# Start-up order of loads and projections, PSUM bank rotation for the first group's row maxima, later V bias add, and retuned schedule constants

A Trainium2 kernel in raw Bass, reviewed for correctness before it was run.

## The reference

~~~python
import numpy as np
import jax
import jax.numpy as jnp
def _softmax(x, axis=-1):
    return jax.nn.softmax(x, axis=axis)
def _gelu(x):
    return jax.nn.gelu(x, approximate=True)
def _silu(x):
    return jax.nn.silu(x)
def _sigmoid(x):
    return jax.nn.sigmoid(x)
def _layernorm(x, axis=-1, eps=1e-05):
    m = jnp.mean(x, axis=axis, keepdims=True)
    v = jnp.var(x, axis=axis, keepdims=True)
    return (x - m) / jnp.sqrt(v + eps)
def _scatter_add(tgt, idx, src, axis=0):
    return tgt.at[idx].add(src)
def _segment_sum(src, seg, n):
    return jax.ops.segment_sum(src, seg, n)
kernel_name = 'mk_seq_postln_d1_jaxref_r8_e9314e'
def setup_inputs(seed: int=0):
    np.random.seed(seed)
    _w = jnp.asarray
    def _L0_attn_setup():
        import jax, jax.numpy as jnp
        import numpy as np
        CHUNK = 64
        HEADS = 16
        def _chunk_mask(T, cs):
            idx = jnp.arange(T)
            blk = idx // cs * cs
            qb = blk[:, None]
            kb = blk[None, :]
            masked = (qb >= kb) & (idx[None, :] - idx[:, None] - 2 * (kb - qb) >= 1)
            return masked
        key = jax.random.key(seed)
        ks = jax.random.split(key, 6)
        B, T, C = (2, 256, 128)
        w = 0.02
        return {'x': jax.random.normal(ks[0], (B, T, C), jnp.float32), 'Wq': jax.random.normal(ks[1], (C, C), jnp.float32) * w, 'bq': jnp.zeros((C,), jnp.float32), 'Wk': jax.random.normal(ks[2], (C, C), jnp.float32) * w, 'bk': jnp.zeros((C,), jnp.float32), 'Wv': jax.random.normal(ks[3], (C, C), jnp.float32) * w, 'bv': jnp.zeros((C,), jnp.float32), 'Wo': jax.random.normal(ks[4], (C, C), jnp.float32) * w, 'bo': jnp.zeros((C,), jnp.float32), 'attn_scale': jnp.full((1,), 1.0 / np.sqrt(C // HEADS), jnp.float32)}
    _L0_attn_in = _L0_attn_setup()
    def _L0_ffn_setup():
        import jax, jax.numpy as jnp
        import numpy as np
        H = 128
        I = 64
        E = 32
        TOP_K = 6
        N_GROUP = 8
        TOPK_GROUP = 4
        SCALE = 2.5
        N_SHARED = 2
        SI = I * N_SHARED
        B, S = (2, 128)
        key = jax.random.key(seed)
        ks = jax.random.split(key, 8)
        x = jax.random.normal(ks[0], (B, S, H), jnp.float32)
        gate_weight = jax.random.normal(ks[1], (E, H), jnp.float32) * 0.02
        e_score_correction_bias = jax.random.normal(ks[2], (E,), jnp.float32) * 0.01
        experts_gate_up = jax.random.normal(ks[3], (E, 2 * I, H), jnp.float32) * 0.02
        experts_down = jax.random.normal(ks[4], (E, H, I), jnp.float32) * 0.02
        shared_gate_w = jax.random.normal(ks[5], (SI, H), jnp.float32) * 0.02
        shared_up_w = jax.random.normal(ks[6], (SI, H), jnp.float32) * 0.02
        shared_down_w = jax.random.normal(ks[7], (H, SI), jnp.float32) * 0.02
        return {'x': x, 'gate_weight': gate_weight, 'e_score_correction_bias': e_score_correction_bias, 'experts_gate_up': experts_gate_up, 'experts_down': experts_down, 'shared_gate_w': shared_gate_w, 'shared_up_w': shared_up_w, 'shared_down_w': shared_down_w}
    _L0_ffn_in = _L0_ffn_setup()
    _d = {'L0_attn_x': _L0_attn_in['x'], 'L0_attn_Wq': _L0_attn_in['Wq'], 'L0_attn_bq': _L0_attn_in['bq'], 'L0_attn_Wk': _L0_attn_in['Wk'], 'L0_attn_bk': _L0_attn_in['bk'], 'L0_attn_Wv': _L0_attn_in['Wv'], 'L0_attn_bv': _L0_attn_in['bv'], 'L0_attn_Wo': _L0_attn_in['Wo'], 'L0_attn_bo': _L0_attn_in['bo'], 'L0_attn_attn_scale': _L0_attn_in['attn_scale'], 'L0_ffn_gate_weight': _L0_ffn_in['gate_weight'], 'L0_ffn_e_score_correction_bias': _L0_ffn_in['e_score_correction_bias'], 'L0_ffn_experts_gate_up': _L0_ffn_in['experts_gate_up'], 'L0_ffn_experts_down': _L0_ffn_in['experts_down'], 'L0_ffn_shared_gate_w': _L0_ffn_in['shared_gate_w'], 'L0_ffn_shared_up_w': _L0_ffn_in['shared_up_w'], 'L0_ffn_shared_down_w': _L0_ffn_in['shared_down_w']}
    _x0 = _d['L0_attn_x']
    _d['L0_attn_x'] = jax.random.normal(jax.random.fold_in(jax.random.key(seed), 1), (2, 1024, 128), dtype=_x0.dtype)
    del _x0
    return _d
def reference(L0_attn_x, L0_attn_Wq, L0_attn_bq, L0_attn_Wk, L0_attn_bk, L0_attn_Wv, L0_attn_bv, L0_attn_Wo, L0_attn_bo, L0_attn_attn_scale, L0_ffn_gate_weight, L0_ffn_e_score_correction_bias, L0_ffn_experts_gate_up, L0_ffn_experts_down, L0_ffn_shared_gate_w, L0_ffn_shared_up_w, L0_ffn_shared_down_w):
    def _L0_attn_ref(x, Wq, bq, Wk, bk, Wv, bv, Wo, bo, attn_scale):
        import jax, jax.numpy as jnp
        import numpy as np
        CHUNK = 64
        HEADS = 16
        def _chunk_mask(T, cs):
            idx = jnp.arange(T)
            blk = idx // cs * cs
            qb = blk[:, None]
            kb = blk[None, :]
            masked = (qb >= kb) & (idx[None, :] - idx[:, None] - 2 * (kb - qb) >= 1)
            return masked
        B, T, C = x.shape
        H = HEADS
        D = C // H
        q = (x @ Wq.T + bq).reshape(B, T, H, D)
        k = (x @ Wk.T + bk).reshape(B, T, H, D)
        v = (x @ Wv.T + bv).reshape(B, T, H, D)
        scores = jnp.einsum('bqhd,bkhd->bhqk', q, k) * attn_scale[0]
        mask = _chunk_mask(T, CHUNK)
        scores = jnp.where(mask[None, None], -jnp.inf, scores)
        attn = jax.nn.softmax(scores, axis=-1)
        out = jnp.einsum('bhqk,bkhd->bqhd', attn, v).reshape(B, T, C)
        return out @ Wo.T + bo
    def _L0_ffn_ref(x, gate_weight, e_score_correction_bias, experts_gate_up, experts_down, shared_gate_w, shared_up_w, shared_down_w):
        import jax, jax.numpy as jnp
        import numpy as np
        H = 128
        I = 64
        E = 32
        TOP_K = 6
        N_GROUP = 8
        TOPK_GROUP = 4
        SCALE = 2.5
        N_SHARED = 2
        SI = I * N_SHARED
        B, S = (2, 128)
        b, s, h = x.shape
        xf = x.reshape(-1, h)
        T = xf.shape[0]
        logits = xf.astype(jnp.float32) @ gate_weight.astype(jnp.float32).T
        scores = jax.nn.sigmoid(logits)
        sfc = scores + e_score_correction_bias[None, :]
        gs = E // N_GROUP
        group_scores = sfc.reshape(T, N_GROUP, gs).max(axis=-1)
        _, gidx = jax.lax.top_k(group_scores, TOPK_GROUP)
        gmask = jnp.zeros((T, N_GROUP), bool).at[jnp.arange(T)[:, None], gidx].set(True)
        smask = jnp.repeat(gmask, gs, axis=1)
        masked = jnp.where(smask, sfc, 0.0)
        _, topk_idx = jax.lax.top_k(masked, TOP_K)
        tw = jnp.take_along_axis(scores, topk_idx, axis=1)
        tw = tw / (tw.sum(-1, keepdims=True) + 1e-20)
        tw = (tw * SCALE).astype(xf.dtype)
        combine = jnp.zeros((T, E), xf.dtype).at[jnp.arange(T)[:, None], topk_idx].add(tw)
        def expert_step(acc, inp):
            gu, dn, c = inp
            g = xf @ gu[:I].T
            u = xf @ gu[I:].T
            o = jax.nn.silu(g) * u @ dn.T
            return (acc + c[:, None] * o, None)
        routed, _ = jax.lax.scan(expert_step, jnp.zeros_like(xf), (experts_gate_up, experts_down, combine.T))
        sh = jax.nn.silu(xf @ shared_gate_w.T) * (xf @ shared_up_w.T)
        shared_out = sh @ shared_down_w.T
        return (routed + shared_out).reshape(b, s, h)
    x = L0_attn_x
    x = _layernorm(x + _L0_attn_ref(x, L0_attn_Wq, L0_attn_bq, L0_attn_Wk, L0_attn_bk, L0_attn_Wv, L0_attn_bv, L0_attn_Wo, L0_attn_bo, L0_attn_attn_scale), axis=-1)
    x = _layernorm(x + _L0_ffn_ref(x, L0_ffn_gate_weight, L0_ffn_e_score_correction_bias, L0_ffn_experts_gate_up, L0_ffn_experts_down, L0_ffn_shared_gate_w, L0_ffn_shared_up_w, L0_ffn_shared_down_w), axis=-1)
    return x
_drawn_inputs = setup_inputs
def setup_inputs(seed=0):
    import zlib
    import numpy as np
    out = dict(_drawn_inputs(seed))
    spreads = {'L0_attn_bq': (0.0, 0.8),
     'L0_attn_bk': (0.0, 0.8),
     'L0_attn_bv': (0.0, 0.384),
     'L0_attn_bo': (0.0, 0.1)}
    factors = {'L0_attn_Wq': 8.0,
     'L0_attn_Wk': 8.0,
     'L0_attn_Wv': 8.0,
     'L0_ffn_gate_weight': 8.0,
     'L0_ffn_e_score_correction_bias': 8.0,
     'L0_ffn_experts_gate_up': 8.0,
     'L0_ffn_experts_down': 8.0,
     'L0_ffn_shared_gate_w': 8.0,
     'L0_ffn_shared_up_w': 8.0,
     'L0_ffn_shared_down_w': 8.0}
    for name, (base, spread) in spreads.items():
        noise = np.random.default_rng([zlib.crc32(name.encode()), seed]).standard_normal(out[name].shape)
        drawn = base * np.exp(spread * noise) if base else spread * noise
        out[name] = jnp.asarray(drawn.astype(out[name].dtype))
    for name, factor in factors.items():
        out[name] = (out[name] * factor).astype(out[name].dtype)
    return out
~~~

## The kernel before

This version passed the check below.

Parts that the change does not touch are left out, as marked.

~~~python
import concourse.bass as bass
from concourse import mybir
from concourse.alu_op_type import AluOpType as ALU
from contextlib import ExitStack
P = 128
B, T, C = 2, 1024, 128
HEADS, D = 16, 8
CHUNK = 64
E, I, TOP_K = 32, 64, 6
N_GROUP, TOPK_GROUP = 8, 4
ROUTE_SCALE = 2.5
EPS = 1e-5
BANK = 512
NTOK = B * T
NT = NTOK // P
NC = NTOK // BANK
KT = T // P
HG = 4
GPB = HEADS // HG
NG = B * GPB
STRIP = P // HG
NS = 3
NPAIR = E // 2
WIDE_G = N_GROUP + 8 - TOPK_GROUP
WIDE_E = E + 8 - TOP_K
NU = NPAIR + 1
ROWS_QK = 48
MROW = 96
K_MAX = 72
K_EXP = MROW + 3
ONES = float.fromhex("0x1.007f000000000p+0")
# ... lines 32 to 54 left out
MAXU, EXPU = max_units(), exp_units()
NM = len(MAXU) + 1
NE = len(EXPU)
EXPS_UP_TO = {kt: sum(u[0] >= kt for u in EXPU) for kt in range(KT)}
PIECE = 256
PIECES = [(kt, c0) for kt in range(KT - 1, -1, -1) for c0 in range(0, P * (kt + 1), PIECE)]
NV = len(PIECES)
PIECES_UP_TO = {kt: sum(p[0] >= kt for p in PIECES) for kt in range(KT)}
UPPER_DONE = PIECES_UP_TO[KT // 2]
QUAD = 4
TAIL = ([("out", 0, t) for t in range(QUAD)] + [("turn", 0, 0), ("proj", 0, 0)]
        + [("out", 1, t) for t in range(QUAD)] + [("turn", 1, 0), ("x1T", 0, 0), ("proj", 1, 0), ("logit", 0, 0),
                                                  ("x1T", 1, 0), ("logit", 1, 0), ("comb", 1, 0)])
TAIL_AT = dict(zip([*range(14), 18, 20, 31], range(len(TAIL))))
NORM_AT = (7, 14)
ROUTER_AT = 22
LAST = -3e38
def attention_order():
    ev, mm, vv = ([(g, n) for g in range(NG) for n in range(k)] for k in (NE, NM, NV))
    hop, rows_latency, load = 200, 4500, 6000
    LEAD = 1.7
    t = act = dve = tail_ready = 0.0
    e_done, x_done, m_done, v_done = {}, {}, {}, {}
    copied = {(-1, 0): 0.0, (-1, 1): 0.0}
    act_todo, pe_order, act_order, masks_before = [], [], [], []
    tt = [(0, n) for n in range(len(TAIL))]
    i = {"e": 0, "m": 0, "v": 0, "t": 0}
    lag = {"out": 800, "turn": 900, "proj": 1100, "x1T": 1500, "logit": 700, "comb": 0}
    streams = {"e": ev, "m": mm, "v": vv, "t": tt}
    def run_act(until):
        nonlocal act
        while act_todo:
            what, g, n, ready, cost = min(act_todo, key=lambda a: max(a[3], act))
            start = max(ready, act)
            if start > until:
                return
            act_todo.remove((what, g, n, ready, cost))
            act = start + cost
            act_order.append((what, g, n))
            {"x": x_done, "c": copied, "t": {}}[what][g, n] = act + hop
    def ready_e():
# ... lines 96 to 100 left out
        if order >= 2:
            pg, pk = (order - 2) // KT, KT - 1 - (order - 2) % KT
            out = max(out, v_done.get((pg, PIECES_UP_TO[pk] - 1), 1e18) - 300)
        return out
    def ready_m():
        k = i["m"]
        g, n = mm[k]
        if k / NM - i["e"] / NE > LEAD and i["e"] < len(ev):
            return 1e18
        out = m_done.get(mm[k - 2], 1e18) if k >= 2 else 0
        if n == NM - 1:
            out = max(out, m_done[g, n - 1] + 5 * hop)
        if g >= NS:
            out = max(out, e_done.get((g - NS, NE - 1), 1e18) + load)
        return out
    def ready_v():
        g, n = vv[i["v"]]
        kt, c0 = PIECES[n]
        out = x_done.get((g, EXPS_UP_TO[kt] - 1), 1e18) + (1600 if n + 1 == PIECES_UP_TO[kt] else 0)
        if kt == KT - 1:
            out = max(out, copied.get((g - 1, c0 // BANK), 1e18))
        return out
    def ready_t():
        return tail_ready if i["m"] == len(mm) else 1e18
    while any(i[k] < len(s) for k, s in streams.items()):
        run_act(t)
        ready = [(f(), rank, k) for rank, (k, f, s) in enumerate(
            (("t", ready_t, tt), ("m", ready_m, mm), ("e", ready_e, ev), ("v", ready_v, vv))) if i[k] < len(s)]
        now = [c for c in ready if c[0] <= t]
        if not now and act_todo and min(c[0] for c in ready) > min(max(a[3], act) for a in act_todo):
            run_act(min(max(a[3], act) for a in act_todo))
            continue
        when, _, k = min(now, key=lambda c: c[1]) if now else min(ready)
        t = max(t, when)
        if k == "e":
# ... lines 136 to 179 left out
def build(nc, a, out):
    f32, bf16, f32r = mybir.dt.float32, mybir.dt.bfloat16, mybir.dt.float32r
    u32 = mybir.dt.uint32
    ACT, AX = mybir.ActivationFunctionType, mybir.AxisListType
    ctx = ExitStack()
    with ctx:
        def sb(name, shape, dt):
            return ctx.enter_context(nc.sbuf_tensor(name, shape, dt))
        def sem(name):
            return ctx.enter_context(nc.semaphore(name))
# ... lines 190 to 213 left out
        with ExitStack() as early:
            def first(name, shape, dt):
                return early.enter_context(nc.sbuf_tensor(name, shape, dt))
# ... lines 217 to 230 left out
        def piece_of(n):
            at[0] += n
            return work[:, at[0] - n:at[0]]
        sc, sfc, comb, ex = (piece_of(KT * E) for _ in range(4))
        cres = piece_of(KT * E)
        gs, g_rest = (piece_of(KT * WIDE_G).rearrange("p (t g) -> p t g", g=WIDE_G) for _ in range(2))
        msk, rest = (piece_of(KT * WIDE_E).rearrange("p (t e) -> p t e", e=WIDE_E) for _ in range(2))
        keep = piece_of(KT * N_GROUP).rearrange("p (t g) -> p t g", g=N_GROUP)
        g8, m8 = (piece_of(KT * 8).rearrange("p (t k) -> p t k", k=8) for _ in range(2))
        cpart = rows_k[:, NS - 1, 0:KT * 3 * E].rearrange("p (t h e) -> p t h e", h=3, e=E)
        combT = rows_q[0:3 * E, NS - 1, 0:NTOK]
        sel = rows_q[0:3 * E, NS - 1, NTOK:NTOK + NPAIR * P]
        ps = ctx.enter_context(nc.psum_tensor("ps", [P, 8 * BANK], f32))
        def bank(n, cols=BANK, at=0):
            return ps[:, n * BANK + at:n * BANK + at + cols]
        s_w = sem("s_w")
        s_xt = [sem(f"s_xt{n}") for n in range(NC)]
        s_c = sem("s_c")
        s_c2 = sem("s_c2")
        s_mw = sem("s_mw")
        s_gw = [sem("s_gw0"), sem("s_gw1")]
        s_bqs = sem("s_bqs")
        s_pj = sem("s_pj")
        s_q32 = sem("s_q32")
        s_split = sem("s_split")
        s_parts = sem("s_parts")
        s_scr = [sem("s_scr0"), sem("s_scr1")]
        s_vp = sem("s_vp")
        s_v = sem("s_v")
        s_zero0 = sem("s_zero0")
        s_zero = sem("s_zero")
# ... lines 262 to 279 left out
            sem(n) for n in ("s_g", "s_u", "s_cb", "s_sg", "s_au", "s_hh", "s_hhi", "s_hlo", "s_dn", "s_mo", "s_t4", "s_y4"))
        s_y, s_xb, s_gl, s_mk, s_lk = sem("s_y"), sem("s_xb"), sem("s_gl"), sem("s_mk"), sem("s_lk")
        s_out = [sem("s_out0"), sem("s_out1")]
        s_tc = [sem("s_tc6"), sem("s_tc7")]
        scr = a["scratch"]
        def pairs(i):
            return i - i // NU
        def wait_read(eng, i):
            if i % NU < NPAIR:
                eng.wait_ge(s_au, pairs(i + 1))
            else:
                eng.wait_ge(s_hh, i + 1)
        ACC, BACK = 6, 7
        BACK_AT = {33: 0, 38: 1, 55: 2}
        SUM_AT = {at + 2: n for at, n in BACK_AT.items()}
        ROOT_AT = {NORM_AT[0] + 1: (2, 2 * QUAD), NORM_AT[1] + 1: (3, 3 * QUAD),
                   **{at + 2: (4 + n, QUAD * n) for at, n in SUM_AT.items()}, NC * NU: (7, 3 * QUAD)}
        def tail_bank(b, k):
            which = k % 2 if b == 0 else 1
            return s_tc[which], bank(6 + which)
        def tail_count(b, k):
            return k // 2 + 1 if b == 0 else len(TAIL) // 2 + k + 1
        def wait_step(eng, b, k):
            eng.wait_ge(tail_bank(b, k)[0], tail_count(b, k))
        pe_order, act_order, masks_before, _ = attention_order()
        block = ctx.enter_context(nc.Block())
        @block.sync
        def _(sp):
            sp.dma_start(wq[:, :], a["wqT"]).then_inc(s_w, 16)
            sp.dma_start(wk[:, :], a["wkT"]).then_inc(s_w, 16)
            sp.dma_start(bq[:, :], a["bq"]).then_inc(s_w, 16)
            sp.dma_start(bk[:, :], a["bk"]).then_inc(s_w, 16)
            sp.dma_start(scale[:, :], a["attn_scale"].to_broadcast([P, 1])).then_inc(s_w, 16)
            for n in range(NC):
                sp.dma_start(xT[:, n * BANK:(n + 1) * BANK], a["xT"][:, n * BANK:(n + 1) * BANK]).then_inc(s_xt[n], 16)
            sp.dma_start(wv[:, :], a["wvT"]).then_inc(s_c, 16)
            sp.dma_start(bvb[:, :], a["bv"].to_broadcast([P, C])).then_inc(s_c, 16)
            sp.dma_start(identb[:, :], a["ident_bf16"]).then_inc(s_c, 16)
            sp.dma_start(mask_qk[:, :], a["mask_qk"]).then_inc(s_c, 16)
            sp.dma_start(ident[:, :], a["ident"]).then_inc(s_c, 16)
            def load_rows(g):
                if g == GPB:
                    sp.wait_ge(s_scr[1], 16 * NC)
                b, r = g // GPB, slice((g % GPB) * STRIP, (g % GPB + 1) * STRIP)
                s = g % NS
                for which, dst, reps in ((0, rows_q, None), (1, rows_k, 3)):
                    part = scr[which, b, :, r, :].rearrange("h (d j) t -> h d (j t)", d=D)
                    if reps is None:
                        spans = ((0, 24, part), (24, 16, part[0:2]), (40, 8, part[0]))
                    else:
                        spans = ((0, 24, part[0:1].to_broadcast([3, D, HG * T])),
                                 (24, 16, part[1:2].to_broadcast([2, D, HG * T])), (40, 8, part[2]))
                    for at, n, src in spans:
                        sp.dma_start(dst[at:at + n, s, :], src).then_inc(s_rows[s], 16)
            for n in range(2 * NC):
                q_or_k, n4 = n % 2, n // 2
# ... lines 336 to 339 left out
                if n == NC - 1:
                    sp.wait_ge(s_scr[0], 16 * NC)
                    sp.wait_ge(s_zero0, 3)
                    load_rows(0)
# ... lines 344 to 347 left out
            sp.dma_start(wo[:, :], a["woT"]).then_inc(s_c2, 16)
            sp.dma_start(bob[:, :], a["bo"].to_broadcast([P, C])).then_inc(s_c2, 16)
            sp.dma_start(gate_w[:, :], a["gateT"]).then_inc(s_c2, 16)
            sp.dma_start(ebias[:, :], a["ebias"].to_broadcast([P, E])).then_inc(s_c2, 16)
            def load_unit(u):
                if u >= 2:
# ... lines 354 to 361 left out
            for g in range(NG):
# ... lines 363 to 370 left out
                if g == NG - 2:
                    sp.wait_ge(s_st, NE * (NG - 2))
                    sp.dma_start(sel, a["sel"]).then_inc(s_mw, 16)
            for n in range(NC):
# ... lines 375 to 377 left out
            for s in range(2):
                sp.wait_ge(s_out[s], 16 * NC // 2)
        @block.gpsimd
        def _(pool):
            for s in range(1, NS):
                pool.memset(rows_q[0:MROW, s, :].bitcast(f32), 0.0).then_inc(s_zero, 1)
                pool.memset(rows_k[0:MROW, s, :].bitcast(f32), 0.0).then_inc(s_zero, 1)
                pool.wait_ge(s_zero, 3 * s - 1)
                pool.memset(rows_k[MROW:P, s, :].bitcast(f32), ONES).then_inc(s_zero, 1)
                pool.wait_ge(s_zero, 3 * s)
            pool.memset(half[:, :], -0.5).then_inc(s_hf, 1)
# ... lines 389 to 392 left out
            def values(g):
                pool.wait_ge(s_v, 2 * (g // GPB + 1))
                if g >= 2:
                    pool.wait_ge(s_pv, NV * (g - 1))
                c0 = (g % GPB) * STRIP
                src = V[:, (g // GPB) * KT:(g // GPB + 1) * KT, c0:c0 + STRIP]
                pool.tensor_copy(Vg[:, g % 2, :, :, 0:D],
                                 src.rearrange("p k (j d) -> p k j d", d=D)).then_inc(s_vg, 1)
                pool.wait_ge(s_vg, g + 1)
            def mask(g, kt):
                pool.wait_ge(s_ex, NE * g + EXPS_UP_TO[kt])
                v = probs[:, (KT - 1 - kt) % 2, :].rearrange("p (j t) -> p j t", j=HG)
                first_chunk = v[0:CHUNK, :, kt * P:(kt + 1) * P].rearrange("p j (c t) -> p j c t", c=2)
                second_chunk = v[CHUNK:P, :, kt * P + CHUNK:(kt + 1) * P]
                pool.affine_select(out=first_chunk, in_=first_chunk, compare_op=ALU.is_ge, fill=0.0, base=0,
                                   pattern=[[0, HG], [-2 * P, 2], [1, CHUNK]], channel_multiplier=-1).then_inc(s_mk, 1)
                n = 2 * (KT * g + KT - 1 - kt)
                pool.wait_ge(s_mk, n + 1)
                pool.affine_select(out=second_chunk, in_=second_chunk, compare_op=ALU.is_ge, fill=0.0, base=0,
                                   pattern=[[0, HG], [1, CHUNK]], channel_multiplier=-1).then_inc(s_mk, 1)
                pool.wait_ge(s_mk, n + 2)
            def split_unit(u):
# ... lines 415 to 418 left out
                pool.wait_ge(s_gs, 2 * u + 2)
            def root(n, at, k):
                pool.wait_ge(s_ve, n + 1)
                pool.tensor_tensor(rstd[:, at:at + k], ve[:, at:at + k], half[:, at:at + k], ALU.pow).then_inc(s_rs, 1)
                pool.wait_ge(s_rs, n + 1)
            values(0)
            pool.wait_ge(s_c2, 16 * 5)
            pool.tensor_tensor(x[:, :, :], x[:, :, :], bob[:, :].unsqueeze(1).to_broadcast([P, NT, C]),
                               ALU.add).then_inc(s_xb, 1)
            pool.wait_ge(s_xb, 1)
            u = 0
# ... lines 430 to 440 left out
            def low_part(i):
                pool.wait_ge(s_hhi, i + 1)
                if i >= 2:
                    pool.wait_ge(s_dn, i - 1)
                pool.tensor_tensor(hlo[:, i % 2, :], hh[:, i % 2, :], hhi[:, i % 2, :], ALU.subtract).then_inc(s_hlo, 1)
            for i in range(NC * NU):
                if i in ROOT_AT:
                    n, at_ = ROOT_AT[i]
                    root(n, at_, QUAD)
                low_part(i)
            root(*ROOT_AT[NC * NU], QUAD)
        @block.scalar
        def _(act):
            act.wait_ge(s_w, 80)
            act.activation(bqs[:, :], bq[:, :], ACT.Copy, scale=scale[:, 0:1]).then_inc(s_bqs, 1)
            act.wait_ge(s_bqs, 1)
            for n in range(2 * NC):
                act.wait_ge(s_pj, n + 1)
                if n >= 2:
                    act.wait_ge(s_parts, n - 1)
                how = dict(scale=scale[:, 0:1], bias=bqs[:, 0:1]) if n % 2 == 0 else dict(bias=bk[:, 0:1])
                act.activation(q32[:, n % 2, :], bank(n % 2), ACT.Identity, **how).then_inc(s_q32, 1)
                act.activation(parts[:, n, 0, :], bank(n % 2), ACT.Identity, **how).then_inc(s_q32, 1)
            def exponentials(g, n):
                kt, j, per, stride = EXPU[n]
                cols = P * (kt + 1)
                act.wait_ge(s_st, NE * g + n + 1)
                if KT * g + KT - 1 - kt >= 2:
                    pg, pk = (g, kt + 2) if kt + 2 < KT else (g - 1, kt + 2 - KT)
                    act.wait_ge(s_pv, NV * pg + PIECES_UP_TO[pk])
                src = ps[:, (n % 2) * 2 * BANK:(n % 2 + 1) * 2 * BANK]
                if per > 1:
                    src = src[:, 0:per * stride].rearrange("p (j n) -> p j n", j=per)[:, :, 0:cols]
                    dst = probs[:, (KT - 1 - kt) % 2, :].rearrange("p (j n) -> p j n", j=HG)[:, j:j + per, 0:cols]
                else:
                    src = src[:, 0:cols]
                    dst = probs[:, (KT - 1 - kt) % 2, j * T:j * T + cols]
                act.activation(dst, src, ACT.Exp).then_inc(s_ex, 1)
            def copy_output(g, h):
                act.wait_ge(s_pv, NV * g + (UPPER_DONE if h else NV))
                act.copy(oT[:, g, h * BANK:(h + 1) * BANK], bank(4 + h)).then_inc(s_ea[h], 1)
            def tail_step(b, k):
                kind, q, _ = TAIL[k]
                n, (o, src) = 2 * b + q, tail_bank(b, k)
                if kind == "turn":
                    act.wait_ge(s_t2, n + 1)
                    act.copy(attT[:, :], src).then_inc(o, 1)
                elif kind == "x1T":
                    act.wait_ge(s_t3, n + 1)
                    if n == 0:
                        act.wait_ge(s_vg, NG)
                    act.copy(x1hi[:, n * BANK:(n + 1) * BANK], src).then_inc(s_hi, 1)
                elif kind == "logit":
                    act.wait_ge(s_lg, n + 1)
                    if n == 2:
                        act.wait_ge(s_cp, 1)
                    act.activation(ex[:, q * QUAD * E:(q + 1) * QUAD * E], src[:, 0:QUAD * E], ACT.Exp,
                                   scale=-1.0).then_inc(o, 1)
                elif kind == "comb":
                    act.wait_ge(s_ct, b + 1)
                    act.copy(combT[:, b * T:(b + 1) * T], src[0:3 * E, :].bitcast(bf16)).then_inc(s_cT, 1)
            for kind, g, n in act_order:
                if kind == "x":
# ... lines 504 to 508 left out
            def expert_sum(n):
                act.wait_ge(s_dn, NU * (n + 1))
                if n >= 2:
                    act.wait_ge(s_t4, n - 1)
                act.copy(moT[:, n % 2, :], bank(ACC)).then_inc(s_mo, 1)
            def high_part(i):
                act.wait_ge(s_hh, i + 1)
# ... lines 516 to 518 left out
            for i in range(NC * NU + 1):
# ... lines 520 to 523 left out
                if i < NC * NU:
                    act.wait_ge(s_g, i + 1)
                    if i >= 2:
                        wait_read(act, i - 2)
                    act.activation(sg[:, i % 2, :], bank(i % 2), ACT.Silu).then_inc(s_sg, 1)
                if i >= 1:
                    high_part(i - 1)
            expert_sum(NC - 1)
        @block.vector
        def _(dve):
            dve.memset(rows_q[0:MROW, 0, :].bitcast(f32), 0.0).then_inc(s_zero0, 1)
            dve.memset(rows_k[0:MROW, 0, :].bitcast(f32), 0.0).then_inc(s_zero0, 1)
            dve.memset(rows_k[MROW:P, 0, :].bitcast(f32), ONES).then_inc(s_zero0, 1)
            for n in range(2 * NC):
                s = n % 2
                dve.wait_ge(s_q32, 2 * n + 2)
                dve.tensor_tensor(r32[:, s, :], q32[:, s, :], parts[:, n, 0, :], ALU.subtract).then_inc(s_split, 1)
                dve.wait_ge(s_split, 2 * n + 1)
                dve.tensor_copy(parts[:, n, 1, :], r32[:, s, :]).then_inc(s_split, 1)
                dve.wait_ge(s_split, 2 * n + 2)
                dve.tensor_tensor(parts[:, n, 2, :], r32[:, s, :], parts[:, n, 1, :], ALU.subtract).then_inc(s_parts, 1)
            for n in range(NC):
                dve.wait_ge(s_vp, n + 1)
                dve.tensor_tensor(V[:, 4 * n:4 * n + 4, :], bank(2 + n % 2).rearrange("p (t c) -> p t c", c=C),
                                  bvb[:, :].unsqueeze(1).to_broadcast([P, 4, C]), ALU.add).then_inc(s_v, 1)
            def maxima(g):
                for n, (cells, m, part) in enumerate(MAXU):
                    j, qt = cells[0][:2]
                    per = len(cells)
                    dve.wait_ge(s_sm, NM * g + n + 1)
                    src = bank(6 + n % 2, per * m).rearrange("p (j m) -> p j m", j=per)
                    dve.tensor_reduce(mx[:, part, j:j + per, qt], src, AX.X, ALU.max).then_inc(s_mxd, 1)
                wide = KT - BANK // P
                dve.wait_ge(s_mxd, (NM - 1) * (g + 1))
                dve.tensor_tensor(mx[:, 0, :, 0:wide], mx[:, 0, :, 0:wide], mx[:, 1, :, 0:wide],
                                  ALU.max).then_inc(s_mxc, 1)
                if g >= 1:
                    dve.wait_ge(s_mrow[(g - 1) % NS], 48 * ((g - 1) // NS + 1))
                top = bank(6, P)[0:HG * KT, :]
                dve.wait_ge(s_sm, NM * (g + 1))
                dve.tensor_scalar(mh[:, 0, :], top, -1.0, None, ALU.mult).then_inc(s_mc, 1)
                dve.wait_ge(s_mc, 3 * g + 1)
                dve.scalar_tensor_tensor(mr[:, :], top, -1.0, mh[:, 0, :], ALU.mult, ALU.subtract).then_inc(s_mc, 1)
                dve.wait_ge(s_mc, 3 * g + 2)
                dve.tensor_copy(mh[:, 1, :], mr[:, :]).then_inc(s_mc, 1)
                dve.wait_ge(s_mc, 3 * g + 3)
                dve.tensor_tensor(mh[:, 2, :], mr[:, :], mh[:, 1, :], ALU.subtract).then_inc(s_mh, 1)
            for g in range(NG):
                maxima(g)
            dve.wait_ge(s_c2, 16 * 5)
            dve.tensor_copy(gate_hi[:, :], gate_w[:, :]).then_inc(s_gl, 1)
            dve.wait_ge(s_gl, 1)
            dve.tensor_tensor(gate_lo[:, :], gate_w[:, :], gate_hi[:, :], ALU.subtract).then_inc(s_gl, 1)
            dve.wait_ge(s_xb, 1)
            count = [0]
            def link(*steps):
                if count[0]:
                    dve.wait_ge(s_lk, count[0])
                for step in steps:
                    step().then_inc(s_lk, 1)
                count[0] += len(steps)
            def output(b, k):
                _, q, i = TAIL[k]
                t, (done, src) = KT * b + QUAD * q + i, tail_bank(b, k)
                o = src.rearrange("p (h e) -> p h e", e=STRIP)
                dve.wait_ge(s_t1, t + 1)
# ... lines 590 to 593 left out
                if t == 0:
                    dve.wait_ge(s_v, NC)
                dve.tensor_tensor(att[:, i * C:(i + 1) * C].rearrange("p (h d) -> p h d", d=D), o[:, :, 0:D],
                                  rec[:, t % 2, :].unsqueeze(2).to_broadcast([P, HEADS, D]),
                                  ALU.mult).then_inc(done, 1)
            def residual(b, k):
                n, (done, src) = 2 * b + TAIL[k][1], tail_bank(b, k)
                dve.wait_ge(s_wo, n + 1)
                quad = x[:, QUAD * n:QUAD * (n + 1), :]
                dve.tensor_tensor(quad, src.rearrange("p (t c) -> p t c", c=C), quad, ALU.add).then_inc(done, 1)
            def statistics(b, k):
                n, (done, _) = 2 * b + TAIL[k][1], tail_bank(b, k)
# ... lines 606 to 608 left out
            def aggregate(n, before):
# ... lines 610 to 613 left out
                quad = slice(QUAD * n, QUAD * (n + 1))
                dve.tensor_scalar(ve[:, quad], mv[:, quad, 1], EPS, None, ALU.add).then_inc(s_ve, 1)
            def first_norm(n, before):
                dve.wait_ge(s_rs, before + 1)
# ... lines 618 to 620 left out
            def x1_low(b, k):
                n, (done, src) = 2 * b + TAIL[k][1], tail_bank(b, k)
                dve.wait_ge(s_hi, n + 1)
                cols = slice(n * BANK, (n + 1) * BANK)
                dve.tensor_tensor(x1lo[:, cols], src, x1hi[:, cols], ALU.subtract).then_inc(done, 1)
            sc3, sfc3, comb3, cres3 = (v.rearrange("p (t e) -> p t e", e=E) for v in (sc, sfc, comb, cres))
            per = E // N_GROUP
            by_token = [P, KT, E]
            def router(b, n):
# ... lines 630 to 672 left out
                elif n == 10:
                    link(lambda: dve.tensor_copy(cpart[:, :, 1, :], cres3))
                    dve.wait_ge(s_lk, count[0])
                    dve.tensor_tensor(cpart[:, :, 2, :], cres3, cpart[:, :, 1, :], ALU.subtract).then_inc(s_cp, 1)
            def tail(b, at):
                k = TAIL_AT.get(at - 1)
                if k is not None and TAIL[k][0] == "out":
# ... lines 680 to 697 left out
            def second_sum(n):
# ... lines 699 to 701 left out
                dve.tensor_tensor(yy[:, n % 2, :, :], bank(BACK).rearrange("p (t c) -> p t c", c=C),
                                  x[:, QUAD * n:QUAD * (n + 1), :], ALU.add).then_inc(s_y4, 1)
            def second_norm(n, step):
                if step == 0:
# ... lines 706 to 717 left out
            for i in range(NC * NU):
# ... lines 719 to 727 left out
                    dve.wait_ge(s_hlo, i - 1)
                if u < NPAIR:
                    dve.tensor_tensor(au[:, i % 2, :], bank(2 + i % 2), sg[:, i % 2, :], ALU.mult).then_inc(s_au, 1)
                    dve.wait_ge(s_au, pairs(i + 1))
                    dve.wait_ge(s_cb, pairs(i + 1))
                    dve.tensor_tensor(hh[:, i % 2, :], bank(4 + i % 2), au[:, i % 2, :], ALU.mult).then_inc(s_hh, 1)
                else:
                    dve.tensor_tensor(hh[:, i % 2, :], bank(2 + i % 2), sg[:, i % 2, :], ALU.mult).then_inc(s_hh, 1)
            for step in (0, 1, 2, 4):
                second_norm(NC - 1, step)
        @block.tensor
        def _(pe):
            pe.wait_ge(s_w, 80)
            for n in range(2 * NC):
                if n % 2 == 0:
                    pe.wait_ge(s_xt[n // 2], 16)
                if n >= 2:
                    pe.wait_ge(s_q32, 2 * (n - 1))
                n4 = n // 2
                pe.matmul(bank(n % 2), (wq, wk)[n % 2][:, :], xT[:, n4 * BANK:(n4 + 1) * BANK],
                          start=True, stop=True).then_inc(s_pj, 1)
            pe.wait_ge(s_c, 16 * 5)
            for n in range(NC):
                if n >= 2:
                    pe.wait_ge(s_v, n - 1)
                for t in range(4):
                    tt = 4 * n + t
                    mm = pe.matmul(bank(2 + n % 2, P, t * P), xT[:, tt * P:(tt + 1) * P], wv[:, :],
                                   start=True, stop=True)
                mm.then_inc(s_vp, 1)
            def max_unit(g, n):
                s = g % NS
                if n == 0:
                    pe.wait_ge(s_rows[s], 96 * (g // NS + 1))
                if n >= 2:
                    pe.wait_ge(s_mxd, (NM - 1) * g + n - 1)
                elif g >= 1 and n == 1:
                    pe.wait_ge(s_mxd, (NM - 1) * g)
                elif g >= 1:
                    pe.wait_ge(s_mc, 3 * g - 1)
                if n == NM - 1:
                    pe.wait_ge(s_mxc, g + 1)
                    pe.transpose(bank(6, P)[0:HG * KT, :], mx[:, 0, :, :].rearrange("p j q -> p (j q)"),
                                 ident[:, :]).then_inc(s_sm, 1)
                    return
                cells, _, part = MAXU[n]
                for j, qt, k0, m, at in cells:
                    q = rows_q[0:K_MAX, s, j * T + qt * P:j * T + (qt + 1) * P]
                    mm = pe.matmul(bank(6 + n % 2, m, at), q, rows_k[0:K_MAX, s, j * T + k0:j * T + k0 + m],
                                   start=True, stop=part == 1)
                    if part == 0:
                        mm = pe.matmul(bank(6 + n % 2, P, at), identb[:, :], mask_qk[:, :], start=False, stop=True)
                mm.then_inc(s_sm, 1)
            def exp_unit(g, n):
                s = g % NS
                kt, j0, per, stride = EXPU[n]
                if n == 0:
                    pe.wait_ge(s_rows[s], 96 * (g // NS + 1))
                    pe.wait_ge(s_mrow[s], 48 * (g // NS + 1))
                if NE * g + n >= 2:
                    pe.wait_ge(s_ex, NE * g + n - 1)
                cols = P * (kt + 1)
                for a_ in range(per):
                    j = j0 + a_
                    base = (n % 2) * 2 * BANK + a_ * stride
                    k = rows_k[0:K_EXP, s, j * T + kt * P:j * T + (kt + 1) * P]
                    for c0 in range(0, cols, BANK):
                        m = min(BANK, cols - c0)
                        mm = pe.matmul(ps[:, base + c0:base + c0 + m], k, rows_q[0:K_EXP, s, j * T + c0:j * T + c0 + m],
                                       start=True, stop=True)
                mm.then_inc(s_st, 1)
            def values(g, n):
                kt, c0 = PIECES[n]
                if kt == KT - 1:
                    pe.wait_ge(s_vg, g + 1)
                    if g >= 1:
                        pe.wait_ge(s_ea[c0 // BANK], g)
                pe.wait_ge(s_ex, NE * g + EXPS_UP_TO[kt])
                if n + 1 == PIECES_UP_TO[kt]:
                    pe.wait_ge(s_mk, 2 * (KT * g + KT - kt))
                m = min(PIECE, P * (kt + 1) - c0)
                for j in range(HG):
                    mm = pe.matmul(ps[STRIP * j:STRIP * (j + 1), 4 * BANK + c0:4 * BANK + c0 + m],
                                   Vg[:, g % 2, kt, j, :], probs[:, (KT - 1 - kt) % 2, j * T + c0:j * T + c0 + m],
                                   start=kt == KT - 1 and c0 % BANK == 0, stop=n + 1 in (UPPER_DONE, NV),
                                   tile_position=(0, STRIP * j), skip_group_check=True)
                mm.then_inc(s_pv, 1)
            def tail_step(b, k):
                kind, q, i = TAIL[k]
                n, (done, dst) = 2 * b + q, tail_bank(b, k)
                if b == 0 and k < 2:
                    pe.wait_ge(*((s_mc, 3 * NG - 1) if k == 0 else (s_mxd, (NM - 1) * NG)))
                else:
                    pe.wait_ge(done, tail_count(b, k) - 1)
                if kind == "out":
                    if q == 0 and i == 0:
                        for h in range(2):
                            pe.wait_ge(s_ea[h], GPB * (b + 1))
                    t = QUAD * q + i
                    for g in range(GPB):
                        mm = pe.transpose(dst[:, g * P:(g + 1) * P], oT[:, b * GPB + g, t * P:(t + 1) * P], ident[:, :])
                    mm.then_inc(s_t1, 1)
                elif kind == "turn":
                    last = TAIL.index(("out", q, QUAD - 1))
                    wait_step(pe, b, last)
                    wait_step(pe, b, last - 1)
                    for t in range(QUAD):
                        mm = pe.transpose(dst[:, t * P:(t + 1) * P], att[:, t * C:(t + 1) * C], ident[:, :])
                    mm.then_inc(s_t2, 1)
                elif kind == "proj":
                    wait_step(pe, b, TAIL.index(("turn", q, 0)))
                    for t in range(QUAD):
                        mm = pe.matmul(dst[:, t * P:(t + 1) * P], attT[:, t * P:(t + 1) * P], wo[:, :],
                                       start=True, stop=True)
                    mm.then_inc(s_wo, 1)
                elif kind == "x1T":
                    pe.wait_ge(s_x1, QUAD * (n + 1))
                    for t in range(QUAD):
                        mm = pe.transpose(dst[:, t * P:(t + 1) * P], x[:, QUAD * n + t, :], ident[:, :])
                    mm.then_inc(s_t3, 1)
                elif kind == "logit":
                    wait_step(pe, b, TAIL.index(("x1T", q, 0)))
                    pe.wait_ge(s_gl, 2)
                    for t in range(QUAD):
# ... lines 852 to 855 left out
                        mm = pe.matmul(o, x1lo[:, cols], gate_hi[:, :], start=False, stop=True)
                    mm.then_inc(s_lg, 1)
                else:
                    pe.wait_ge(s_cp, b + 1)
                    for t in range(KT):
                        mm = pe.transpose(dst.bitcast(bf16)[0:3 * E, t * P:(t + 1) * P],
                                          cpart[:, t, :, :].rearrange("p h e -> p (h e)"), identb[:, :])
                    mm.then_inc(s_ct, 1)
            for kind, g, n in pe_order:
                if kind == "e":
# ... lines 866 to 872 left out
            def up(i):
                n, u = i // NU, i % NU
                cols = slice(n * BANK, (n + 1) * BANK)
                for half_, dst, ready in ((0, bank(i % 2), s_g), (1, bank(2 + i % 2), s_u)):
# ... lines 877 to 882 left out
                    pe.matmul(dst, w_hi[:, u, w], x1lo[:, cols], start=False, stop=False)
                    pe.matmul(dst, w_lo[:, u, w], x1hi[:, cols], start=False, stop=True).then_inc(ready, 1)
                if u < NPAIR:
                    if i >= 2:
# ... lines 887 to 889 left out
                    pe.matmul(bank(4 + i % 2), sel[:, u * P:(u + 1) * P], combT[:, cols],
                              start=True, stop=True).then_inc(s_cb, 1)
            def down(i):
                n, u = i // NU, i % NU
# ... lines 894 to 898 left out
                pe.matmul(bank(ACC), w_lo[:, u, w], hhi[:, i % 2, :], start=False, stop=False)
                pe.matmul(bank(ACC), w_hi[:, u, w], hlo[:, i % 2, :], start=False, stop=u == NU - 1).then_inc(s_dn, 1)
            def back(n):
                pe.wait_ge(s_mo, n + 1)
                pe.wait_ge(*((s_y4, n) if n else (s_cT, 2)))
                for t in range(QUAD):
                    mm = pe.transpose(bank(BACK, P, t * P), moT[:, n % 2, t * P:(t + 1) * P], ident[:, :])
                mm.then_inc(s_t4, 1)
            pe.wait_ge(s_gs, 2 * NU)
            pe.wait_ge(s_mw, 16)
            for h in range(2):
                pe.wait_ge(s_ea[h], NG)
            for i in range(NC * NU + 2):
                if i < NC * NU:
# ... lines 913 to 920 left out
def kernel(**inputs):
# ... lines 922 to 954 left out
    for name, array in arrays.items():
        array = np.ascontiguousarray(array)
        feeds[f"in_{name}"] = array
        a[name] = nc.dram_tensor(f"in_{name}", array.shape, mb.dt.from_np(array.dtype), kind="ExternalInput").ap()
    a["scratch"] = nc.dram_tensor("scratch", (2, B, 3, C, T), mb.dt.bfloat16).ap()
    out = nc.dram_tensor("out", (NTOK, C), mb.dt.float32, kind="ExternalOutput").ap()
# ... lines 961 to 964 left out
~~~

## The change

The change shortens the start of the attention phase. The first x chunk and `wq` are loaded first, so the first projection starts without waiting for the other weights. The V projections get four banks of their own, and their bias adds move behind the first group's maxima on VectorE. Group 0's maxima rotate over four PSUM banks instead of two, the transposed maxima move to the bank of the last max unit, and the order model's constants are retuned.

~~~diff
--- before.py
+++ after.py
@@ -70,10 +70,10 @@
 ROUTER_AT = 22
 LAST = -3e38
 def attention_order():
     ev, mm, vv = ([(g, n) for g in range(NG) for n in range(k)] for k in (NE, NM, NV))
-    hop, rows_latency, load = 200, 4500, 6000
-    LEAD = 1.7
+    hop, rows_latency, load = 240, 4500, 6000
+    LEAD = 1.5
     t = act = dve = tail_ready = 0.0
     e_done, x_done, m_done, v_done = {}, {}, {}, {}
     copied = {(-1, 0): 0.0, (-1, 1): 0.0}
     act_todo, pe_order, act_order, masks_before = [], [], [], []
@@ -115,9 +115,9 @@
         return out
     def ready_v():
         g, n = vv[i["v"]]
         kt, c0 = PIECES[n]
-        out = x_done.get((g, EXPS_UP_TO[kt] - 1), 1e18) + (1600 if n + 1 == PIECES_UP_TO[kt] else 0)
+        out = x_done.get((g, EXPS_UP_TO[kt] - 1), 1e18) + (1200 if n + 1 == PIECES_UP_TO[kt] else 0)
         if kt == KT - 1:
             out = max(out, copied.get((g - 1, c0 // BANK), 1e18))
         return out
     def ready_t():
@@ -242,8 +242,9 @@
         sel = rows_q[0:3 * E, NS - 1, NTOK:NTOK + NPAIR * P]
         ps = ctx.enter_context(nc.psum_tensor("ps", [P, 8 * BANK], f32))
         def bank(n, cols=BANK, at=0):
             return ps[:, n * BANK + at:n * BANK + at + cols]
+        s_wq = sem("s_wq")
         s_w = sem("s_w")
         s_xt = [sem(f"s_xt{n}") for n in range(NC)]
         s_c = sem("s_c")
         s_c2 = sem("s_c2")
@@ -288,8 +289,12 @@
             if i % NU < NPAIR:
                 eng.wait_ge(s_au, pairs(i + 1))
             else:
                 eng.wait_ge(s_hh, i + 1)
+        TOP = 6 + NM % 2
+        FIRST_BANKS = (6, 7, 0, 1)
+        def max_bank(g, n):
+            return FIRST_BANKS[n % len(FIRST_BANKS)] if g == 0 else 6 + n % 2
         ACC, BACK = 6, 7
         BACK_AT = {33: 0, 38: 1, 55: 2}
         SUM_AT = {at + 2: n for at, n in BACK_AT.items()}
         ROOT_AT = {NORM_AT[0] + 1: (2, 2 * QUAD), NORM_AT[1] + 1: (3, 3 * QUAD),
@@ -304,15 +309,18 @@
         pe_order, act_order, masks_before, _ = attention_order()
         block = ctx.enter_context(nc.Block())
         @block.sync
         def _(sp):
-            sp.dma_start(wq[:, :], a["wqT"]).then_inc(s_w, 16)
+            def load_chunk(n):
+                sp.dma_start(xT[:, n * BANK:(n + 1) * BANK], a["xT"][:, n * BANK:(n + 1) * BANK]).then_inc(s_xt[n], 16)
+            load_chunk(0)
+            sp.dma_start(wq[:, :], a["wqT"]).then_inc(s_wq, 16)
+            sp.dma_start(bq[:, :], a["bq"]).then_inc(s_w, 16)
+            sp.dma_start(scale[:, :], a["attn_scale"].to_broadcast([P, 1])).then_inc(s_w, 16)
             sp.dma_start(wk[:, :], a["wkT"]).then_inc(s_w, 16)
-            sp.dma_start(bq[:, :], a["bq"]).then_inc(s_w, 16)
             sp.dma_start(bk[:, :], a["bk"]).then_inc(s_w, 16)
-            sp.dma_start(scale[:, :], a["attn_scale"].to_broadcast([P, 1])).then_inc(s_w, 16)
-            for n in range(NC):
-                sp.dma_start(xT[:, n * BANK:(n + 1) * BANK], a["xT"][:, n * BANK:(n + 1) * BANK]).then_inc(s_xt[n], 16)
+            for n in range(1, NC):
+                load_chunk(n)
             sp.dma_start(wv[:, :], a["wvT"]).then_inc(s_c, 16)
             sp.dma_start(bvb[:, :], a["bv"].to_broadcast([P, C])).then_inc(s_c, 16)
             sp.dma_start(identb[:, :], a["ident_bf16"]).then_inc(s_c, 16)
             sp.dma_start(mask_qk[:, :], a["mask_qk"]).then_inc(s_c, 16)
@@ -450,9 +458,9 @@
                 low_part(i)
             root(*ROOT_AT[NC * NU], QUAD)
         @block.scalar
         def _(act):
-            act.wait_ge(s_w, 80)
+            act.wait_ge(s_w, 64)
             act.activation(bqs[:, :], bq[:, :], ACT.Copy, scale=scale[:, 0:1]).then_inc(s_bqs, 1)
             act.wait_ge(s_bqs, 1)
             for n in range(2 * NC):
                 act.wait_ge(s_pj, n + 1)
@@ -541,26 +549,22 @@
                 dve.wait_ge(s_split, 2 * n + 1)
                 dve.tensor_copy(parts[:, n, 1, :], r32[:, s, :]).then_inc(s_split, 1)
                 dve.wait_ge(s_split, 2 * n + 2)
                 dve.tensor_tensor(parts[:, n, 2, :], r32[:, s, :], parts[:, n, 1, :], ALU.subtract).then_inc(s_parts, 1)
-            for n in range(NC):
-                dve.wait_ge(s_vp, n + 1)
-                dve.tensor_tensor(V[:, 4 * n:4 * n + 4, :], bank(2 + n % 2).rearrange("p (t c) -> p t c", c=C),
-                                  bvb[:, :].unsqueeze(1).to_broadcast([P, 4, C]), ALU.add).then_inc(s_v, 1)
             def maxima(g):
                 for n, (cells, m, part) in enumerate(MAXU):
                     j, qt = cells[0][:2]
                     per = len(cells)
                     dve.wait_ge(s_sm, NM * g + n + 1)
-                    src = bank(6 + n % 2, per * m).rearrange("p (j m) -> p j m", j=per)
+                    src = bank(max_bank(g, n), per * m).rearrange("p (j m) -> p j m", j=per)
                     dve.tensor_reduce(mx[:, part, j:j + per, qt], src, AX.X, ALU.max).then_inc(s_mxd, 1)
                 wide = KT - BANK // P
                 dve.wait_ge(s_mxd, (NM - 1) * (g + 1))
                 dve.tensor_tensor(mx[:, 0, :, 0:wide], mx[:, 0, :, 0:wide], mx[:, 1, :, 0:wide],
                                   ALU.max).then_inc(s_mxc, 1)
                 if g >= 1:
                     dve.wait_ge(s_mrow[(g - 1) % NS], 48 * ((g - 1) // NS + 1))
-                top = bank(6, P)[0:HG * KT, :]
+                top = bank(TOP, P)[0:HG * KT, :]
                 dve.wait_ge(s_sm, NM * (g + 1))
                 dve.tensor_scalar(mh[:, 0, :], top, -1.0, None, ALU.mult).then_inc(s_mc, 1)
                 dve.wait_ge(s_mc, 3 * g + 1)
                 dve.scalar_tensor_tensor(mr[:, :], top, -1.0, mh[:, 0, :], ALU.mult, ALU.subtract).then_inc(s_mc, 1)
@@ -569,8 +573,13 @@
                 dve.wait_ge(s_mc, 3 * g + 3)
                 dve.tensor_tensor(mh[:, 2, :], mr[:, :], mh[:, 1, :], ALU.subtract).then_inc(s_mh, 1)
             for g in range(NG):
                 maxima(g)
+                if g == 0:
+                    for n in range(NC):
+                        dve.wait_ge(s_vp, n + 1)
+                        dve.tensor_tensor(V[:, 4 * n:4 * n + 4, :], bank(2 + n).rearrange("p (t c) -> p t c", c=C),
+                                          bvb[:, :].unsqueeze(1).to_broadcast([P, 4, C]), ALU.add).then_inc(s_v, 1)
             dve.wait_ge(s_c2, 16 * 5)
             dve.tensor_copy(gate_hi[:, :], gate_w[:, :]).then_inc(s_gl, 1)
             dve.wait_ge(s_gl, 1)
             dve.tensor_tensor(gate_lo[:, :], gate_w[:, :], gate_hi[:, :], ALU.subtract).then_inc(s_gl, 1)
@@ -736,10 +745,12 @@
             for step in (0, 1, 2, 4):
                 second_norm(NC - 1, step)
         @block.tensor
         def _(pe):
-            pe.wait_ge(s_w, 80)
+            pe.wait_ge(s_wq, 16)
             for n in range(2 * NC):
+                if n == 1:
+                    pe.wait_ge(s_w, 64)
                 if n % 2 == 0:
                     pe.wait_ge(s_xt[n // 2], 16)
                 if n >= 2:
                     pe.wait_ge(s_q32, 2 * (n - 1))
@@ -747,44 +758,45 @@
                 pe.matmul(bank(n % 2), (wq, wk)[n % 2][:, :], xT[:, n4 * BANK:(n4 + 1) * BANK],
                           start=True, stop=True).then_inc(s_pj, 1)
             pe.wait_ge(s_c, 16 * 5)
             for n in range(NC):
-                if n >= 2:
-                    pe.wait_ge(s_v, n - 1)
                 for t in range(4):
                     tt = 4 * n + t
-                    mm = pe.matmul(bank(2 + n % 2, P, t * P), xT[:, tt * P:(tt + 1) * P], wv[:, :],
+                    mm = pe.matmul(bank(2 + n, P, t * P), xT[:, tt * P:(tt + 1) * P], wv[:, :],
                                    start=True, stop=True)
                 mm.then_inc(s_vp, 1)
             def max_unit(g, n):
                 s = g % NS
                 if n == 0:
                     pe.wait_ge(s_rows[s], 96 * (g // NS + 1))
-                if n >= 2:
-                    pe.wait_ge(s_mxd, (NM - 1) * g + n - 1)
-                elif g >= 1 and n == 1:
+                turn = len(FIRST_BANKS) if g == 0 else 2
+                if n >= turn and n < NM - 1:
+                    pe.wait_ge(s_mxd, (NM - 1) * g + n + 1 - turn)
+                elif g >= 1 and n == 0:
                     pe.wait_ge(s_mxd, (NM - 1) * g)
                 elif g >= 1:
                     pe.wait_ge(s_mc, 3 * g - 1)
                 if n == NM - 1:
                     pe.wait_ge(s_mxc, g + 1)
-                    pe.transpose(bank(6, P)[0:HG * KT, :], mx[:, 0, :, :].rearrange("p j q -> p (j q)"),
+                    pe.transpose(bank(TOP, P)[0:HG * KT, :], mx[:, 0, :, :].rearrange("p j q -> p (j q)"),
                                  ident[:, :]).then_inc(s_sm, 1)
                     return
                 cells, _, part = MAXU[n]
                 for j, qt, k0, m, at in cells:
                     q = rows_q[0:K_MAX, s, j * T + qt * P:j * T + (qt + 1) * P]
-                    mm = pe.matmul(bank(6 + n % 2, m, at), q, rows_k[0:K_MAX, s, j * T + k0:j * T + k0 + m],
+                    mm = pe.matmul(bank(max_bank(g, n), m, at), q, rows_k[0:K_MAX, s, j * T + k0:j * T + k0 + m],
                                    start=True, stop=part == 1)
                     if part == 0:
-                        mm = pe.matmul(bank(6 + n % 2, P, at), identb[:, :], mask_qk[:, :], start=False, stop=True)
+                        mm = pe.matmul(bank(max_bank(g, n), P, at), identb[:, :], mask_qk[:, :], start=False, stop=True)
                 mm.then_inc(s_sm, 1)
             def exp_unit(g, n):
                 s = g % NS
                 kt, j0, per, stride = EXPU[n]
                 if n == 0:
                     pe.wait_ge(s_rows[s], 96 * (g // NS + 1))
                     pe.wait_ge(s_mrow[s], 48 * (g // NS + 1))
+                if g == 0 and n == 1:
+                    pe.wait_ge(s_v, NC)
                 if NE * g + n >= 2:
                     pe.wait_ge(s_ex, NE * g + n - 1)
                 cols = P * (kt + 1)
                 for a_ in range(per):
@@ -815,9 +827,9 @@
             def tail_step(b, k):
                 kind, q, i = TAIL[k]
                 n, (done, dst) = 2 * b + q, tail_bank(b, k)
                 if b == 0 and k < 2:
-                    pe.wait_ge(*((s_mc, 3 * NG - 1) if k == 0 else (s_mxd, (NM - 1) * NG)))
+                    pe.wait_ge(*((s_mxd, (NM - 1) * NG) if k == 0 else (s_mc, 3 * NG - 1)))
                 else:
                     pe.wait_ge(done, tail_count(b, k) - 1)
                 if kind == "out":
                     if q == 0 and i == 0:
~~~

## The check

The check is the build for the chip, then a run in the instruction-level simulator with its race detector on. The run must end, and the outputs must be finite and agree with the reference within bounds. The ways it can end:

A. it passes
B. a data race: two accesses to the same memory (SBUF, PSUM or DRAM) that nothing orders, a PSUM bank conflict among them
C. a semaphore race: a wait that different increments can meet, or an increment or clear that is not ordered with a wait and can change what the wait sees
D. deadlock or hang: instructions wait on each other for ever, whether the build finds the cycle, the simulator stops, or the run times out
E. NaN or inf turns up in an output or on the way
F. wrong values: finite, but they differ from the reference by more than the check allows
G. a read of memory that was never written or still holds another tile's data, or an access out of bounds
H. the build refuses the kernel: no space, an operand or instruction that the hardware rules do not allow, or a check of the builder such as low-precision accumulation
I. the chip stops the program with an error

## The review, before the run

**Sizes.** NC = 4, KT = 8, HG = 4, NG = 8. From the masking and `wide` = 4, the max units number 27 for part 0 and 11 for part 1. That gives 38 units, NM = 39 and `TOP` = 7. `max_units()` is not shown, but the swapped tail wait also treats bank 7 as the top bank.

**Loads: safe.** `s_w` now collects bq, scale, wk and bk, which is 4 × 16 = 64. ScalarE waits for 64, and TensorE does so at `n == 1`, before it reads `wk`. Projection 0 needs only `s_wq` 16 and `s_xt[0]` 16. No wait value can be met by a partial set.

**V banks 2 to 5: safe.** Each `bank(2 + n)` is written once and read after `dve.wait_ge(s_vp, n + 1)`. Exp unit (0,0) writes banks 0 and 1. Unit (0,1) writes banks 2 and 3 after `pe.wait_ge(s_v, NC)`. The values matmuls on banks 4 and 5 follow that wait in TensorE's order. GpSimd's `values(0)` needs `s_v` ≥ 2, which covers token tiles 0 to 7.

**Top bank: safe.** The transpose into bank 7 waits for `s_mxc`, which follows all 38 reductions. In later groups, unit 0 takes bank 6 after `s_mxd` ≥ 38g. Unit 1 takes bank 7 after `s_mc` ≥ 3g−1, when both reads of `top` are done. The tail's k = 0 and k = 1 waits match this.

**Steady rotation: safe.** In group 0, unit n ≥ 4 waits for `s_mxd` ≥ n−3, so unit n−4 has been reduced. In later groups the wait is n−1 past the group's base, as before. Exp unit (0,0) reuses banks 0 and 1 behind `s_mrow[0]`, which follows all of group 0's maxima.

**Deadlock: none found.** `maxima(0)` needs only the group 0 rows and TensorE's max units. TensorE's V projections no longer wait on VectorE. The V adds follow `maxima(0)` and need only `s_vp`. The constants alter the order within the same modelled dependencies.

**First turn of group 0's rotation: least trusted.** `FIRST_BANKS = (6, 7, 0, 1)` sends unit 2 to bank 0 and unit 3 to bank 1. Those banks last held Q/K projections 6 and 7, and ScalarE reads each of them twice from `bank(n % 2)`. Those reads are complete only at `s_q32` = 14 and 16.

TensorE's last wait on that semaphore is at projection 7: `pe.wait_ge(s_q32, 2 * (n - 1))`, which is 12. That covers projections 0 to 5 only.

For g = 0 and n = 2 or 3, `n >= turn` is false because `turn` is 4, and both `elif` branches need `g >= 1`. These units add no wait. Unit 0 waits for `s_rows[0]` ≥ 96, but that chain stops early:
- `load_rows(0)` is issued at `n == NC - 1`, after the fourth projection's scratch store.
- It waits for `s_scr[0]` ≥ 64, the four stores of batch 0, so only projections 0 to 3 are implied.

The old code ordered this differently. Max units stayed in banks 6 and 7. The first later write to banks 0 and 1 was exp unit (0,0), behind `s_mrow`, hence behind VectorE's whole split loop. The deleted `pe.wait_ge(s_v, n - 1)` also put TensorE behind that loop, which ends with `s_q32` ≥ 16. The first wait that restores the order is unit 4's `s_mxd` ≥ 1, two units too late.

By time, ScalarE probably finishes first, because the scratch round trip takes several microseconds. No semaphore guarantees it. The Trainium skill's PSUM page says hardware does not arbitrate a TensorE write against another engine's read of one bank and quadrant. A detector that follows semaphore order should report units 2 and 3 against ScalarE's reads.

**Numerics and shapes.** Arithmetic, shapes and `start` flags are unchanged, so the values should agree if the timing holds. A smaller doubt is that early SBUF buffers may be reused in lines not shown, and `bvb` is now read later.

Chances: A 0.14, B 0.77, C 0.01, D 0.02, E 0.01, F 0.02, G 0.01, H 0.01, I 0.01.

Forecast: B.

## The result

The version failed with a data race.

~~~text
PsumBankConflict: PSUM bank conflict (core 0): PE WRITE(ps) and the earlier Activation READ(ps) both use PSUM bank 0, partitions 0-31, and nothing orders them: the earlier instruction is Activation instruction #15 and engine PE is only synchronized with Activation instructions through #13. Two engines may not access one 2048-byte PSUM bank within the same 32-partition quadrant at the same time, reads included and whether or not their bytes overlap (here partitions 0-127 on Activation and 0-127 on PE): the bank is one single-ported RAM per partition and the hardware does not arbitrate. On trn2 the NEFF runs to completion and NRT reports TRAINIUM_NC_ERROR_TYPE_PSUM_COLLISION (NRT_EXEC_COMPLETED_WITH_ERR, code 1004), a colliding read can return corrupted data and a colliding Activation or DVE write is mostly dropped; measured for every pairing of a PE write, an Activation read or write and a DVE read or write in one block, clean across quadrants and across banks. Order the two with a semaphore wait, or put them on different banks. (neuron-cc's scheduler fences such pairs, in a pass concourse does not run; Tile serializes the accesses to each PSUM bank.)
Prior Instruction I-931 : ACT Activation out=[dt.bfloat16@oT_set+13312:[[16384, 128], [1, 512]]] in=[dt.float32@ps_set:[[4096, 128], [1, 512]], dt.float32@bqs_set:[[1, 128], [1, 1]], dt.float32@scale_set:[[1, 128], [1, 1]], 0] func=ActivationFunctionType.Identity  update:S[s_q32]++1
Current Instruction I-3589 :  PE Matmult out=[dt.float32@ps_set:[[4096, 128], [1, 256]]] in=[dt.bfloat16@rows_k_set+2816:[[12288, 72], [1, 256]], dt.bfloat16@rows_q_set+2816:[[12288, 72], [1, 128]]] start_tensor_calc=True stop_tensor_calc=False tile_size=(128, 128) tile_position=(0, 0) 
~~~

## The repair

A later version passed the same check. Against the failing version:

~~~diff
--- before.py
+++ after.py
@@ -762,18 +762,20 @@
                 for t in range(4):
                     tt = 4 * n + t
                     mm = pe.matmul(bank(2 + n, P, t * P), xT[:, tt * P:(tt + 1) * P], wv[:, :],
                                    start=True, stop=True)
                 mm.then_inc(s_vp, 1)
             def max_unit(g, n):
                 s = g % NS
                 if n == 0:
                     pe.wait_ge(s_rows[s], 96 * (g // NS + 1))
+                if g == 0 and n == 2:
+                    pe.wait_ge(s_q32, 4 * NC)
                 turn = len(FIRST_BANKS) if g == 0 else 2
                 if n >= turn and n < NM - 1:
                     pe.wait_ge(s_mxd, (NM - 1) * g + n + 1 - turn)
                 elif g >= 1 and n == 0:
                     pe.wait_ge(s_mxd, (NM - 1) * g)
                 elif g >= 1:
                     pe.wait_ge(s_mc, 3 * g - 1)
                 if n == NM - 1:
                     pe.wait_ge(s_mxc, g + 1)
~~~

## Why

The fault is a missing order between ScalarE's last reads of the Q/K projection banks and TensorE's first reuse of those banks for group 0's maxima.

**Reader.** ScalarE reads each projection twice from `bank(n % 2)`, once into `q32` and once into `parts`, and each read adds 1 to `s_q32`. Projections 6 and 7 are the last projections in banks 0 and 1. Their reads are complete at `s_q32` = 14 and 16.

**Writer.** `FIRST_BANKS = (6, 7, 0, 1)` sends max unit 2 of group 0 to bank 0 and unit 3 to bank 1. With `turn` = 4, `n >= turn` is false for both, and both `elif` branches need `g >= 1`. The two units therefore add no wait. TensorE's last wait on the semaphore is `pe.wait_ge(s_q32, 2 * (n - 1))` at n = 7, which is 12 and covers projections 0 to 5.

**The message.** Count the `bqs` activation as #1. Projection n is then #2n+2 and #2n+3.
- Projection 5 ends at #13, the last activation with which TensorE is synchronized.
- Projection 6 is #14 and #15.

The prior instruction #15 reads bank 0 with `bqs` as bias and `scale` as scale, the form of an even n. Its output is bf16, which is the copy into `parts`. The numbering rule is inferred, but all these details fit it.

The matmul takes 72 rows, which is `K_MAX`. Its offset 2816 is 2 × 1024 + 6 × 128, so j = 2 and qt = 6. It writes 256 columns from the start of bank 0 with stop off, so it is a part 0 cell. In group 0 it must be unit 2. From unit 4 on, `s_mxd` ≥ 1 puts TensorE behind VectorE's split loop, whose last wait on `s_q32` is for 16.

**Why the version before was ordered.** Its max units stayed in banks 6 and 7. Its V projections also waited with `pe.wait_ge(s_v, n - 1)` for V adds that followed the split loop. The change removed that wait and gave banks 0 and 1 an earlier writer. By the code, keeping the old wait and the old place of the V adds would have ordered the new banks too (not run).

**Repair.** The added lines are `if g == 0 and n == 2:` and `pe.wait_ge(s_q32, 4 * NC)`. With NC = 4 the value is 16, which is every increment that ScalarE makes on `s_q32`. Unit 2 therefore starts after both reads of projection 6, and unit 3 follows in TensorE's program order, after both reads of projection 7.

This is a real order, so it cures the fault and does not merely silence the check. It adds no cycle: those activations depend on `s_pj` and `s_parts`, which come before the maxima.

The repair touches nothing else. The load order, `s_wq`, the V banks, `TOP`, the swapped tail wait and the retuned constants stay as they were and pass.

**Not settled.** Bank 1 was not reported separately; that max unit 3 and the reads of projection 7 are unordered in the same way is read from the code (not run). The message also does not show that the two accesses overlapped in time, only that nothing orders them.

## On a chip

It could do harm if the two accesses overlapped: the Trainium skill's PSUM page says that hardware does not arbitrate a TensorE write against a ScalarE read of one bank and quadrant, that the run ends with status 1004, and that the colliding read mostly returns wrong data. Here wrong reads would corrupt the fp32 copy or the bf16 high part of Q or K. Whether the overlap would occur is not shown, since the rows' round trip through scratch probably lets ScalarE finish first.

## The review in hindsight

The review was right in letter, place and engines. The deciding step was to ask who last used each bank in `FIRST_BANKS` and to put numbers on both sides: "Those reads are complete only at `s_q32` = 14 and 16" against "which is 12. That covers projections 0 to 5 only."

It then closed the indirect route by following `load_rows(0)` back through `s_scr[0]` to projections 0 to 3. The tool confirmed this with its statement that TensorE is synchronized only through #13.

It also saw that the deleted `pe.wait_ge(s_v, n - 1)` had carried the order, and that timing would probably hide the overlap without guaranteeing the order. Its count of 27 and 11 max units rested on lines left out. The reported cell, j = 2 and qt = 6 with 256 columns in unit 2, fits that packing. No real flaw shows.

## What to carry to other kernels

When a rotation of PSUM banks gains new banks, check its first turn separately. A guard such as `n >= turn` adds no wait on the first turn, so check which wait orders the previous owner of each new bank before its first reuse.

Before deleting a wait, list every order that it carried indirectly, because a wait for one buffer may also have put the engine behind another engine's whole loop. Compare the last value the writer has waited for with the value at which the old reads are complete, and do not accept probable timing in place of a semaphore.
